# Patch embedding, rotary attention and soft mixture-of-experts over image and text tokens

A Trainium2 kernel in raw Bass, and a series of changes to it. Each change is traced through the code, then its result is given.

The kernel runs in phases: `embed` projects image patches, `attend` normalizes tokens and applies rotary attention per batch element, `dispatch` forms the softmax weights and accumulates slot inputs in `xacc`, `experts` applies the expert weights, and `combine` mixes their outputs back into the tokens. In each phase every engine has its own program, and counting semaphores order the engines. Tiles pass through double buffers or rings (`px`, `emb_sb`, `disp`, `x`), and a writer waits for a count which shows that the slot's last reader is done. Long loops are `Fori` loops whose wait counts are `Count` objects, linear in the trip index, and `val` turns them into the value to wait for. Operands are split into F32R high and low parts where a product needs more precision.

## The inputs

The reference program's inputs, by name, type and shape:

~~~text
x: float32 [32, 96, 96, 3]
txt: float32 [32, 77, 256]
L0_tok_W: float32 [256, 768]
L0_tok_b: float32 [256]
L0_attn_Wq: float32 [256, 256]
L0_attn_Wk: float32 [256, 256]
L0_attn_Wv: float32 [256, 256]
L0_attn_Wo: float32 [256, 256]
L0_ffn_phi_w: float32 [2048, 256]
L0_ffn_phi_b: float32 [2048]
L0_ffn_expert_w: float32 [64, 256, 256]
L0_ffn_expert_b: float32 [64, 256]
~~~

## The kernel

This version passes the check below. Parts that the changes do not touch are left out, as marked.

~~~python
import numpy as np
import concourse.bass as bass
from concourse import mybir
from contextlib import ExitStack
F32 = mybir.dt.float32
F32R = mybir.dt.float32r
ALU = mybir.AluOpType
ACT = mybir.ActivationFunctionType
AX_X = mybir.AxisListType.X
BATCH, PATCHES, WORDS, C = 32, 36, 77, 256
T = PATCHES + WORDS
TOKENS = BATCH * T
PDIM = 16 * 16 * 3
KP = PDIM // 128
KC = C // 128
HEADS, DH = 16, 16
EXPERTS, SLOTS = 64, 32
E = EXPERTS * SLOTS
EB = E // 128
EPB = 128 // SLOTS
EPS = 1e-5
CLIP_LO, CLIP_HI = -33000.0, 65000.0
GH = 4
GROUPS = HEADS // GH
TE = T + 1
FULL_TILES = TOKENS // 128
TAIL = TOKENS - FULL_TILES * 128
TILES = FULL_TILES + 1
TG = 4
class Count:
    def __init__(self, k, per, rest):
        self.k, self.per, self.rest = k, per, rest
    def __add__(self, n):
        return Count(self.k, self.per, self.rest + n)
    __radd__ = __add__
    def __sub__(self, n):
        return self + -n
    def __mul__(self, n):
        return Count(self.k, self.per * n, self.rest * n)
    __rmul__ = __mul__
def val(n):
    return n if isinstance(n, int) else n.k * n.per + n.rest
def head_of(g, j):
    return 8 * (g // 2) + 2 * j + g % 2
def embed(nc, patches, wt, bias_row, emb, loads):
    tiles = BATCH * PATCHES // 128
    with ExitStack() as ctx:
        sb = lambda name, shape, dt=F32: ctx.enter_context(nc.sbuf_tensor(f"embed_{name}", shape, dt))
        sem = lambda name: ctx.enter_context(nc.semaphore(f"embed_{name}"))
        px = sb("px", [128, 2, KP, 128])
        wt_sb = sb("wt_sb", [128, KP, C])
        bias = sb("tok_bias", [128, C])
        emb_sb = sb("emb_sb", [128, 2, C])
        raw = [sb(f"raw{n}", list(hi.shape)) for n, (_, hi, _) in enumerate(loads)]
        acc = [ctx.enter_context(nc.psum_tensor(f"embed_acc{i}", [128, C], F32)) for i in range(2)]
        px_in = [sem("px_in0"), sem("px_in1")]
        w_in, b_in = sem("tok_w_in"), sem("tok_b_in")
        raw_in = [sem(f"raw_in{n}") for n in range(len(loads))]
        hi_done, lo_done = sem("hi_done"), sem("lo_done")
        mm_done, emb_ready, emb_out = sem("emb_mm"), sem("emb_ready"), [sem("emb_out0"), sem("emb_out1")]
        block = ctx.enter_context(nc.Block())
        @block.sync
        def _(sp):
            sp.dma_start(wt_sb[:], wt).then_inc(w_in, 16)
            sp.dma_start(bias[:], bias_row.broadcast_to([128, C])).then_inc(b_in, 16)
            for t in range(tiles + 2):
                if t < tiles:
                    if t >= 2:
                        sp.wait_ge(mm_done, t - 1)
                    sp.dma_start(px[:, t % 2], patches[t]).then_inc(px_in[t % 2], 16)
                if t >= 2:
                    sp.wait_ge(emb_ready, t - 1)
                    sp.dma_start(emb[(t - 2) * 128:(t - 1) * 128, :], emb_sb[:, t % 2]).then_inc(emb_out[t % 2], 16)
            for i in range(2):
                sp.wait_ge(emb_out[i], 16 * ((tiles + 1 - i) // 2))
        @block.scalar
        def _(act):
            for n, (src, _, _) in enumerate(loads):
                act.dma_start(raw[n][:], src).then_inc(raw_in[n], 16)
            for n, (_, hi, _) in enumerate(loads):
                act.wait_ge(raw_in[n], 16)
                nc.scalar.activation(hi[:], raw[n][:], ACT.Copy).then_inc(hi_done, 1)
        @block.gpsimd
        def _(pool):
            for n, (_, hi, lo) in enumerate(loads):
                pool.wait_ge(hi_done, val(n + 1))
                nc.gpsimd.tensor_tensor(lo[:], raw[n][:], hi[:].bitcast(F32), ALU.subtract).then_inc(lo_done, 1)
            pool.wait_ge(lo_done, len(loads))
        @block.tensor
        def _(pe):
            pe.wait_ge(w_in, 16)
            for t in range(tiles):
                pe.wait_ge(px_in[t % 2], val(16 * (t // 2 + 1)))
                if t >= 2:
                    pe.wait_ge(emb_ready, val(t - 1))
                for k in range(KP):
                    last = nc.tensor.matmul(acc[t % 2][:], px[:, t % 2, k, :], wt_sb[:, k, :],
                                            start=k == 0, stop=k == KP - 1)
                last.then_inc(mm_done, 1)
        @block.vector
        def _(dve):
            dve.wait_ge(b_in, 16)
            for t in range(tiles):
                dve.wait_ge(mm_done, val(t + 1))
                if t >= 2:
                    dve.wait_ge(emb_out[t % 2], val(16 * (t // 2)))
                nc.vector.tensor_tensor(emb_sb[:, t % 2], acc[t % 2][:], bias[:], ALU.add).then_inc(emb_ready, 1)
def attend(nc, emb, txt, rope_cos, rope_sin, ident, wqk, wv, wo, h2):
    (wqk_hi, wqk_lo), (wv_hi, wv_lo), (wo_hi, wo_lo) = wqk, wv, wo
    with ExitStack() as ctx:
        sb = lambda name, shape, dt=F32: ctx.enter_context(nc.sbuf_tensor(f"attend_{name}", shape, dt))
        pb = lambda name, shape: ctx.enter_context(nc.psum_tensor(f"attend_{name}", shape, F32))
        sem = lambda name: ctx.enter_context(nc.semaphore(f"attend_{name}"))
# ... lines 114 to 147 left out
        h2_out = [sem("h2_out0"), sem("h2_out1")]
        consts = sem("consts")
        stats_ok, mv_ok, xn_ok = sem("stats_ok"), sem("mv_ok"), sem("xn_ok")
        var_ok, rstd_ok = sem("var_ok"), sem("rstd_ok")
        xt_ps_ok, xt_hi_ok, xt_lo_ok = sem("xt_ps_ok"), sem("xt_hi_ok"), sem("xt_lo_ok")
        qk_ok, rope_ok, turned_ok, hi_ok, lo_ok = sem("qk_ok"), sem("rope_ok"), sem("turned_ok"), sem("hi_ok"), sem("lo_ok")
        qkt_ps_ok, qkt_ok = sem("qkt_ps_ok"), sem("qkt_ok")
        v_ps_ok, v_ok = sem("v_ps_ok"), sem("v_ok")
        score_ok, max_ok, sub_ok, exp_ok = sem("score_ok"), sem("max_ok"), sem("sub_ok"), sem("exp_ok")
        pt_ps_ok, pt_ok, pv_ok, ot_ok = sem("pt_ps_ok"), sem("pt_ok"), sem("pv_ok"), sem("ot_ok")
        o_ps_ok, rz_ok, on_ok = sem("o_ps_ok"), sem("rz_ok"), sem("on_ok")
        ont_ps_ok, ont_hi_ok, ont_lo_ok = sem("ont_ps_ok"), sem("ont_hi_ok"), sem("ont_lo_ok")
        wo_ok, h2_ok = sem("wo_ok"), sem("h2_ok")
        block = ctx.enter_context(nc.Block())
        def steps(eng, step):
            straight = lambda b: step(b, lambda n: (b + n) // 2, b % 2, b + 2 < BATCH, b + 1 < BATCH and b >= -1,
                                      0 <= b < BATCH, b >= 1)
            for b in range(-2, 3):
                straight(b)
            with eng.Fori(0, (BATCH - 6) // 2) as k:
                for c in (3, 4):
                    step(Count(k, 2, c), lambda n, c=c: Count(k, 1, (c + n) // 2), c % 2, True, True, True, True)
            for b in range(BATCH - 3, BATCH + 1):
                straight(b)
        @block.sync
        def _(sp):
            sp.dma_start(cos[:], rope_cos).then_inc(tables_in, 16)
            sp.dma_start(sin[:], rope_sin).then_inc(tables_in, 16)
            def load(dst, ld, b, par):
                sp.dma_start(dst[par][0:PATCHES, :], emb[bass.ds(val(b * PATCHES), PATCHES), :]).then_inc(ld[par], 16)
                sp.dma_start(dst[par][PATCHES:T, :], txt[bass.ds(val(b * WORDS), WORDS), :]).then_inc(ld[par], 16)
            for b in range(2):
                load(h_in, h_ld, b, b)
            def step(b, half, par, projects, turns, scores, finishes):
                if projects:
                    sp.wait_ge(xn_ok, val(b + 3))
                    if not isinstance(b, int) or b + 4 < BATCH:
                        load(h_in, h_ld, b + 4, par)
                if scores:
                    if not isinstance(b, int) or b >= 2:
                        sp.wait_ge(h2_ok, val(b - 1))
                    load(h_res, hr_ld, b, par)
                if finishes:
                    sp.wait_ge(h2_ok, val(b))
                    sp.dma_start(h2[bass.ds(val((b - 1) * T), T), :], h_out[1 - par][:]).then_inc(h2_out[1 - par], 16)
            for b in (-2, -1, 0, 1):
                step(b, None, b % 2, True, True, b >= 0, b >= 1)
            with sp.Fori(0, (BATCH - 6) // 2) as k:
                for c in (2, 3):
                    step(Count(k, 2, c), None, c % 2, True, True, True, True)
            for b in range(BATCH - 4, BATCH + 1):
                step(b, None, b % 2, b + 2 < BATCH, True, b < BATCH, True)
            for i in range(2):
                sp.wait_ge(h2_out[i], 16 * (BATCH // 2))
        @block.vector
        def _(dve):
            dve.wait_ge(tables_in, 32)
            for i in range(2):
                nc.vector.memset(stack[i][:], 0.0)
                nc.vector.memset(qt[i][:].bitcast(F32), 0.0)
                nc.vector.memset(kt[i][:].bitcast(F32), 0.0)
                nc.vector.memset(vp[i][:], 0.0).then_inc(consts, 1)
            dve.wait_ge(consts, 2)
            for i in range(2):
                nc.vector.memset(vp[i][:, :, DH:DH + 1], 1.0)
            nc.vector.memset(eps[:], EPS)
            nc.vector.memset(power[:], -0.5).then_inc(consts, 1)
            def softmax_in(b, g):
                dve.wait_ge(score_ok, val(GROUPS * b + g + 1))
                nc.vector.reduce_max(smax[:, g % 2], p_score[g % 2][:, :, 0:T], AX_X).then_inc(max_ok, 1)
                dve.wait_ge(max_ok, val(GROUPS * b + g + 1))
                if g >= 2:
                    dve.wait_ge(pt_ps_ok, val(GROUPS * b + g - 1))
                elif not isinstance(b, int) or b >= 1:
                    dve.wait_ge(pt_ps_ok, val(GROUPS * b + g - 1))
                nc.vector.tensor_tensor(prob[g % 2][:], p_score[g % 2][:, :, 0:T],
                                        smax[:, g % 2].unsqueeze(2).broadcast_to([T, GH, T]),
                                        ALU.subtract).then_inc(sub_ok, 1)
            def step(b, half, par, projects, turns, scores, finishes):
                if projects:
                    dve.wait_ge(h_ld[par], val(32 * (half(2) + 1)))
                    nc.vector.bn_stats(stats[:], h_in[par][:]).then_inc(stats_ok, 1)
                    dve.drain()
                    nc.vector.bn_aggr(mv[:], stats[:]).then_inc(mv_ok, 1)
                if scores:
                    softmax_in(b, 0)
                if projects:
                    dve.wait_ge(rstd_ok, val(b + 3))
                    if not isinstance(b, int) or b >= 0:
                        dve.wait_ge(xt_ps_ok, val(b + 1))
                    nc.vector.tensor_scalar(xn[par][:], h_in[par][:], mv[:, 0:1], rstd[:], ALU.subtract,
                                            ALU.mult).then_inc(xn_ok, 1)
                if scores:
                    softmax_in(b, 1)
                if projects:
                    dve.wait_ge(xt_hi_ok, val(b + 3))
                    if not isinstance(b, int) or b >= 0:
                        dve.wait_ge(v_ps_ok, val(b + 1))
                    nc.vector.tensor_tensor(xt_lo[par][:], xt_ps, xt_hi[par][:].bitcast(F32),
                                            ALU.subtract).then_inc(xt_lo_ok, 1)
                if scores:
                    softmax_in(b, 2)
                if projects:
                    dve.wait_ge(qk_ok, val(b + 3))
                    if not isinstance(b, int) or b >= -1:
                        dve.wait_ge(turned_ok, val(b + 2))
                    qk3 = p_qk[:].rearrange("p (h d) -> p h d", d=DH)
                    nc.vector.tensor_tensor(rope_a[:], qk3, cos[:].unsqueeze(1).broadcast_to([T, 2 * HEADS, DH]),
                                            ALU.mult)
                    for e in range(2):
                        last = nc.vector.tensor_tensor(
                            rope_b[:].rearrange("p h (i e) -> p h i e", e=2)[:, :, :, e],
                            qk3.rearrange("p h (i e) -> p h i e", e=2)[:, :, :, 1 - e],
                            sin[:].rearrange("p (i e) -> p i e", e=2)[:, :, e].unsqueeze(1).broadcast_to(
                                [T, 2 * HEADS, DH // 2]), ALU.mult)
                    last.then_inc(rope_ok, 1)
                if scores:
                    softmax_in(b, 3)
                if finishes:
                    o_ps = p_misc[0:T, :].rearrange("p (g j d) -> p g j d", g=GROUPS, j=GH)
                    dve.wait_ge(o_ps_ok, val(b))
                    nc.vector.reciprocal(rz[:], o_ps[:, :, :, DH]).then_inc(rz_ok, 1)
                    dve.wait_ge(rz_ok, val(b))
                    if not isinstance(b, int) or b >= 2:
                        dve.wait_ge(ont_ps_ok, val(b - 1))
                    nc.vector.tensor_tensor(on[:], o_ps[:, :, :, 0:DH],
                                            rz[:].unsqueeze(3).broadcast_to([T, GROUPS, GH, DH]),
                                            ALU.mult).then_inc(on_ok, 1)
                    dve.wait_ge(ont_hi_ok, val(b))
                    if not isinstance(b, int) or b >= 2:
                        dve.wait_ge(wo_ok, val(b - 1))
                    nc.vector.tensor_tensor(ont_lo[:], xt_ps, ont_hi[:].bitcast(F32), ALU.subtract).then_inc(ont_lo_ok, 1)
                    dve.wait_ge(wo_ok, val(b))
                    dve.wait_ge(hr_ld[1 - par], val(32 * (half(-1) + 1)))
                    if not isinstance(b, int) or b >= 3:
                        dve.wait_ge(h2_out[1 - par], val(16 * half(-1)))
                    nc.vector.tensor_tensor(h_out[1 - par][:], p_v[:, 1, :], h_res[1 - par][:], ALU.add).then_inc(h2_ok, 1)
            steps(dve, step)
        @block.gpsimd
        def _(pool):
            pool.wait_ge(consts, 3)
            def step(b, half, par, projects, turns, scores, finishes):
                if projects:
                    pool.wait_ge(mv_ok, val(b + 3))
                    nc.gpsimd.tensor_tensor(mv[:, 1:2], mv[:, 1:2], eps[:], ALU.add).then_inc(var_ok, 1)
                    pool.wait_ge(var_ok, val(b + 3))
                    if not isinstance(b, int) or b >= -1:
                        pool.wait_ge(xn_ok, val(b + 2))
                    nc.gpsimd.tensor_tensor(rstd[:], mv[:, 1:2], power[:], ALU.pow).then_inc(rstd_ok, 1)
                    pool.wait_ge(rope_ok, val(b + 3))
                    if not isinstance(b, int) or b >= -1:
                        pool.wait_ge(hi_ok, val(2 * (b + 2)))
                    nc.gpsimd.tensor_tensor(turned[:], rope_a[:], rope_b[:], ALU.add).then_inc(turned_ok, 1)
                    for s, slot in ((0, 2), (1, 1)):
                        pool.wait_ge(hi_ok, val(2 * (b + 2) + s + 1))
                        nc.gpsimd.tensor_tensor(stack[par][:, s, :, slot * DH:(slot + 1) * DH].bitcast(F32R),
                                                turned[:, s * HEADS:(s + 1) * HEADS, :],
                                                stack[par][:, s, :, 0:DH], ALU.subtract).then_inc(lo_ok, 1)
            steps(pool, step)
            pool.wait_ge(lo_ok, 2 * BATCH)
        @block.scalar
        def _(act):
            act.wait_ge(consts, 3)
            def exp_group(b, g):
                act.wait_ge(sub_ok, val(GROUPS * b + g + 1))
                nc.scalar.activation(prob[g % 2][:], prob[g % 2][:], ACT.Exp, scale=DH ** -0.5).then_inc(exp_ok, 1)
            def keep_prob_t(b, g):
                act.wait_ge(pt_ps_ok, val(GROUPS * b + g + 1))
                if g >= 2 or not isinstance(b, int) or b >= 1:
                    act.wait_ge(pv_ok, val(GROUPS * b + g - 1))
                nc.scalar.activation(prob_t[g % 2][:], p_turn[g % 2][0:T], ACT.Copy).then_inc(pt_ok, 1)
            def keep_qkt(b, par, n):
                act.wait_ge(qkt_ps_ok, val(4 * (b + 1) + n + 1))
                if n == 0 and (not isinstance(b, int) or b >= 1):
                    act.wait_ge(score_ok, val(GROUPS * b))
                dst = (qt if n < 2 else kt)[1 - par]
                nc.scalar.activation(dst[:, 4 * (n % 2):4 * (n % 2) + 4, 0:T], p_turn[n % 2][:], ACT.Copy).then_inc(qkt_ok, 1)
            def step(b, half, par, projects, turns, scores, finishes):
                if scores:
                    exp_group(b, 0)
                    exp_group(b, 1)
                if projects:
                    act.wait_ge(xt_ps_ok, val(b + 3))
                    if not isinstance(b, int) or b >= 0:
                        act.wait_ge(v_ps_ok, val(b + 1))
                    nc.scalar.activation(xt_hi[par][:], xt_ps, ACT.Copy).then_inc(xt_hi_ok, 1)
                if scores:
                    keep_prob_t(b, 0)
                    keep_prob_t(b, 1)
                if turns:
                    keep_qkt(b, par, 0)
                    keep_qkt(b, par, 1)
                if scores:
                    exp_group(b, 2)
                    keep_prob_t(b, 2)
                if scores:
                    exp_group(b, 3)
                    keep_prob_t(b, 3)
                if turns:
                    keep_qkt(b, par, 2)
                    keep_qkt(b, par, 3)
                    act.wait_ge(v_ps_ok, val(b + 2))
                    if not isinstance(b, int) or b >= 1:
                        act.wait_ge(pv_ok, val(GROUPS * b))
                    nc.scalar.activation(vp[1 - par][:, :, 0:DH], p_v[:, 0, :].rearrange("p (h d) -> p h d", d=DH),
                                         ACT.Copy).then_inc(v_ok, 1)
                if projects:
                    act.wait_ge(turned_ok, val(b + 3))
                    if not isinstance(b, int) or b >= 0:
                        act.wait_ge(qkt_ps_ok, val(4 * (b + 1)))
                    for s, step_ in ((0, 1), (1, 2)):
                        dst = stack[par][:, s].rearrange("p h (r d) -> p h r d", d=DH)[:, :, 0:step_ + 1:step_, :]
                        src = turned[:, s * HEADS:(s + 1) * HEADS, :].unsqueeze(2).broadcast_to([T, HEADS, 2, DH])
                        nc.scalar.activation(dst.bitcast(F32R), src, ACT.Copy).then_inc(hi_ok, 1)
                if finishes:
                    act.wait_ge(ont_ps_ok, val(b))
                    if not isinstance(b, int) or b >= 2:
                        act.wait_ge(wo_ok, val(b - 1))
                    nc.scalar.activation(ont_hi[:], xt_ps, ACT.Copy).then_inc(ont_hi_ok, 1)
                if scores:
                    act.wait_ge(pv_ok, val(GROUPS * (b + 1)))
                    if not isinstance(b, int) or b >= 1:
                        act.wait_ge(o_ps_ok, val(b))
                    nc.scalar.activation(ot_sb[:], p_ot[:], ACT.Copy).then_inc(ot_ok, 1)
            steps(act, step)
        @block.tensor
        def _(pe):
            pe.wait_ge(consts, 3)
            def score(b, par, g):
                if g >= 2 or not isinstance(b, int) or b >= 1:
# ... lines 378 to 481 left out
def dispatch(nc, h2, phi, slot_bias, ident, xacc, ct_out):
    phi_hi, phi_lo = phi
    bias_rows, bias_ones = slot_bias
    with ExitStack() as ctx:
        sb = lambda name, shape, dt=F32: ctx.enter_context(nc.sbuf_tensor(f"dispatch_{name}", shape, dt))
        pb = lambda name, shape: ctx.enter_context(nc.psum_tensor(f"dispatch_{name}", shape, F32))
        sem = lambda name: ctx.enter_context(nc.semaphore(f"dispatch_{name}"))
        RING = 2 * TG
# ... lines 490 to 503 left out
        NB = 4
        XB = EXPERTS // NB
# ... lines 506 to 516 left out
        UNITS = EB // 2
        PER = UNITS // TG
        def steps(eng, step):
            straight = lambda t: step(t, lambda n: (t + n) // 2, t, TAIL if t == FULL_TILES else 128)
            for t in range(-1, TG):
# ... lines 522 to 527 left out
        static = lambda t: isinstance(t, int)
        def products_of(n, xc):
            return PER * (n - xc % TG) - UNITS
        def sums(t, c):
# ... lines 532 to 538 left out
        def _(sp):
# ... lines 540 to 548 left out
            def step(t, half, c, rows):
                if not static(t) or t + 3 < TILES:
                    if static(t) and t < 0:
                        sp.wait_ge(x_ok, 1)
                        load(2, 0)
                    else:
                        sp.wait_ge(x_ok, val(t + 2))
                        load(t + 3, (c + 3) % 2, TAIL if static(t) and t + 3 == FULL_TILES else 128)
                if not static(t) or t >= 1:
                    store(t - 1, (c + 1) % 2,
                          TAIL if static(t) and t - 1 == FULL_TILES else 128)
            for t in range(-1, TG):
                step(t, None, t, 128)
            with sp.Fori(0, (FULL_TILES - 2 * TG) // TG) as k:
                for c in range(TG, 2 * TG):
                    step(Count(k, TG, c), None, c, 128)
            for t in range(FULL_TILES - TG, FULL_TILES + 2):
                step(t, None, t, 128)
            sp.wait_ge(ct_st[0], 64 * ((TILES + 1) // 2))
            sp.wait_ge(ct_st[1], 64 * (TILES // 2))
        @block.vector
        def _(dve):
            for i in range(2):
                nc.vector.memset(xacc[:, i * EB // 2:(i + 1) * EB // 2, :], 0.0).then_inc(acc_ok, 1)
            nc.vector.memset(eps[:], EPS)
            nc.vector.memset(power[:], -0.5).then_inc(consts, 1)
            dve.wait_ge(acc_ok, 2)
            def norm(n, par, xc, rows, half):
                dve.wait_ge(h_ld[par], val(16 * (half + 1)))
                nc.vector.bn_stats(stats[0:rows], h_t[par][0:rows]).then_inc(stats_ok, 1)
                dve.drain()
                nc.vector.bn_aggr(mv[0:rows], stats[0:rows]).then_inc(mv_ok, 1)
            def norm_end(n, par, xc, rows):
                dve.wait_ge(rstd_ok, val(n + 1))
                if not static(n) or n >= 2:
                    dve.wait_ge(kept_ok, val(n - 1))
                    dve.wait_ge(xt_ps_ok, val(n - 1))
                nc.vector.tensor_scalar(xn[xc % 2][0:rows], h_t[par][0:rows], mv[0:rows, 0:1], rstd[0:rows],
                                        ALU.subtract, ALU.mult).then_inc(x_ok, 1)
            def keep_sum(s, u):
                dve.wait_ge(sum_ok, val(s + 1))
                nc.vector.tensor_tensor(xacc[:, 2 * u:2 * u + 2, :], p_sum[u % 2][:], xacc[:, 2 * u:2 * u + 2, :],
                                        ALU.add).then_inc(acc_ok, 1)
            def step(t, half, c, rows):
                live = not static(t) or 0 <= t < TILES
                more = not static(t) or t + 1 < TILES
                nrows = TAIL if static(t) and t + 1 == FULL_TILES else 128
                if live:
                    for b in range(NB):
                        dve.wait_ge(logit_ok, val(NB * t + b + 1))
                        nc.vector.reduce_max(dmax[0:rows, bank(b)], logits[0:rows, bank(b), :], AX_X).then_inc(dmax_ok, 1)
                        dve.wait_ge(dmax_ok, val(NB * t + b + 1))
                        if b == 0 and (not static(t) or t >= RING):
                            dve.wait_ge(acc_ok, val(products_of(t, c) + 2))
                        nc.vector.tensor_tensor(disp[c % RING][0:rows, bank(b), :], logits[0:rows, bank(b), :],
                                                dmax[0:rows, bank(b)].unsqueeze(2).broadcast_to([rows, XB, SLOTS]),
                                                ALU.subtract).then_inc(dsub_ok, 1)
                    nc.vector.reduce_max(cmax[0:rows], logits[0:rows].rearrange("p n s -> p s n"), AX_X).then_inc(cmax_ok, 1)
                    dve.wait_ge(cmax_ok, val(t + 1))
                    if not static(t) or t >= 2:
                        dve.wait_ge(ct_ps_ok, val(4 * (t - 1)))
                    for b in range(NB):
                        nc.vector.tensor_tensor(comb[c % 2][0:rows, bank(b), :], logits[0:rows, bank(b), :],
                                                cmax[0:rows].unsqueeze(1).broadcast_to([rows, XB, SLOTS]),
                                                ALU.subtract).then_inc(csub_ok, 1)
                if more:
                    norm(t + 1, (c + 1) % 2, c + 1, nrows, half(1))
                if live:
                    dve.wait_ge(dexp_ok, val(2 * (t + 1)))
                    if not static(t) or t >= 1:
                        dve.wait_ge(disp_ok, val(t))
                    nc.vector.reduce_sum(dsum[0:rows, 0], disp[c % RING][0:rows], AX_X).then_inc(dsum_ok, 1)
                if more:
                    norm_end(t + 1, (c + 1) % 2, c + 1, nrows)
                if live:
                    dve.wait_ge(dsum_ok, val(t + 1))
                    nc.vector.reciprocal(dsum[0:rows, 1], dsum[0:rows, 0]).then_inc(drec_ok, 1)
                    dve.wait_ge(cexp_ok, val(2 * (t + 1)))
                    if not static(t) or t >= 1:
                        dve.wait_ge(comb_ok, val(t))
                    nc.vector.reduce_sum(csum[0:rows, 0], comb[c % 2][0:rows].rearrange("p n s -> p s n"), AX_X).then_inc(csum_ok, 1)
                    dve.wait_ge(csum_ok, val(t + 1))
                    nc.vector.reciprocal(csum[0:rows, 1], csum[0:rows, 0]).then_inc(crec_ok, 1)
                if more:
                    dve.wait_ge(xt_hi_ok, val(t + 2))
                    nc.vector.tensor_tensor(xt_lo[:, :, 0:nrows], p_turn[0][:, 0:KC, 0:nrows],
                                            xt_hi[:, :, 0:nrows].bitcast(F32), ALU.subtract).then_inc(xt_lo_ok, 1)
                for s, u in sums(t, c):
                    keep_sum(s, u)
            steps(dve, step)
        @block.gpsimd
        def _(pool):
            pool.wait_ge(consts, 1)
            def step(t, half, c, rows):
                live = not static(t) or 0 <= t < TILES
                more = not static(t) or t + 1 < TILES
                nrows = TAIL if static(t) and t + 1 == FULL_TILES else 128
                if more:
                    pool.wait_ge(mv_ok, val(t + 2))
                    nc.gpsimd.tensor_tensor(mv[0:nrows, 1:2], mv[0:nrows, 1:2], eps[0:nrows], ALU.add).then_inc(var_ok, 1)
                    pool.wait_ge(var_ok, val(t + 2))
                    nc.gpsimd.tensor_tensor(rstd[0:nrows], mv[0:nrows, 1:2], power[0:nrows], ALU.pow).then_inc(rstd_ok, 1)
                if live:
                    pool.wait_ge(drec_ok, val(t + 1))
                    d = disp[c % RING][0:rows]
                    nc.gpsimd.tensor_tensor(d, d, dsum[0:rows, 1].unsqueeze(2).broadcast_to([rows, EXPERTS, SLOTS]),
                                            ALU.mult).then_inc(disp_ok, 1)
                    pool.wait_ge(crec_ok, val(t + 1))
                    m = comb[c % 2][0:rows]
                    nc.gpsimd.tensor_tensor(m, m, csum[0:rows, 1].unsqueeze(1).broadcast_to([rows, EXPERTS, SLOTS]),
                                            ALU.mult).then_inc(comb_ok, 1)
            steps(pool, step)
        @block.scalar
        def _(act):
            def step(t, half, c, rows):
                live = not static(t) or 0 <= t < TILES
                more = not static(t) or t + 1 < TILES
                nrows = TAIL if static(t) and t + 1 == FULL_TILES else 128
                two = lambda i: slice(2 * i * XB, 2 * (i + 1) * XB)
                if live:
                    for i in range(2):
                        act.wait_ge(dsub_ok, val(NB * t + 2 * i + 2))
                        d = disp[c % RING][0:rows, two(i), :]
                        nc.scalar.activation(d, d, ACT.Exp).then_inc(dexp_ok, 1)
                    for i in range(2):
                        act.wait_ge(csub_ok, val(NB * t + 2 * i + 2))
                        m = comb[c % 2][0:rows, two(i), :]
                        nc.scalar.activation(m, m, ACT.Exp).then_inc(cexp_ok, 1)
                if not static(t) or t >= 1:
                    prow = TAIL if static(t) and t - 1 == FULL_TILES else 128
                    for q in range(4):
                        act.wait_ge(ct_ps_ok, val(4 * (t - 1) + q + 1))
                        if q == 0 and (not static(t) or t >= 3):
                            act.wait_ge(ct_st[(c + 1) % 2], val(64 * half(-1)))
                        nc.scalar.activation(ct[(c + 1) % 2][:, 4 * q:4 * q + 4, 0:prow], p_turn[q % 2][:, :, 0:prow],
                                             ACT.Copy).then_inc(ct_ok, 1)
                if more:
                    act.wait_ge(xt_ps_ok, val(t + 2))
                    if not static(t) or t >= 0:
                        act.wait_ge(logit_ok, val(NB * (t + 1)))
                    nc.scalar.activation(xt_hi[:, :, 0:nrows], p_turn[0][:, 0:KC, 0:nrows], ACT.Copy).then_inc(xt_hi_ok, 1)
                if live:
                    act.wait_ge(x_ok, val(t + 1))
                    if not static(t) or t >= RING:
                        act.wait_ge(acc_ok, val(products_of(t, c) + 2))
                    nc.scalar.activation(x[c % RING][0:rows], xn[c % 2][0:rows], ACT.Copy).then_inc(kept_ok, 1)
            steps(act, step)
        @block.tensor
        def _(pe):
            def step(t, half, c, rows):
                live = not static(t) or 0 <= t < TILES
                more = not static(t) or t + 1 < TILES
                nrows = TAIL if static(t) and t + 1 == FULL_TILES else 128
                if live:
                    pe.wait_ge(xt_lo_ok, val(t + 1))
                    for b in range(NB):
                        if not static(t) or t >= 1:
# ... lines 706 to 714 left out
                if not static(t) or t >= 1:
                    prow = TAIL if static(t) and t - 1 == FULL_TILES else 128
                    pe.wait_ge(comb_ok, val(t))
                    flat = comb[(c + 1) % 2][0:prow].rearrange("p n s -> p (n s)")
# ... lines 719 to 741 left out
                for m, (s, u) in enumerate(sums(t, c)):
# ... lines 743 to 747 left out
                    if m == 0:
                        pe.wait_ge(disp_ok, val(FULL_TILES + 1 if tail else t - c % TG))
                        pe.wait_ge(kept_ok, val(FULL_TILES + 1 if tail else t - c % TG))
                    pe.wait_ge(acc_ok, val(s + 1))
                    for i in range(2):
                        e = 2 * u + i
                        for n_th, d in enumerate(tiles):
                            last = nc.tensor.matmul(p_sum[u % 2][:, i, :],
                                                    disp[d][0:n].rearrange("p n s -> p (n s)")[:, 128 * e:128 * e + 128],
                                                    x[d][0:n], start=n_th == 0, stop=n_th == len(tiles) - 1)
                    last.then_inc(sum_ok, 1)
            steps(pe, step)
def experts(nc, xacc, wexp, ebias, ident, y_hi, y_lo):
    with ExitStack() as ctx:
        sb = lambda name, shape, dt=F32: ctx.enter_context(nc.sbuf_tensor(f"experts_{name}", shape, dt))
        pb = lambda name, shape: ctx.enter_context(nc.psum_tensor(f"experts_{name}", shape, F32))
        sem = lambda name: ctx.enter_context(nc.semaphore(f"experts_{name}"))
        RING = 8
# ... lines 766 to 788 left out
        def _(dve):
            nc.vector.memset(power[:], -0.5).then_inc(consts, 1)
            nc.vector.tensor_scalar(xacc[:], xacc[:], CLIP_LO, CLIP_HI, ALU.max, ALU.min).then_inc(clip_ok, 1)
            dve.wait_ge(clip_ok, 1)
            for i in range(EB):
                nc.vector.bn_stats(stats[:, i], xacc[:, i]).then_inc(stats_ok, 1)
            dve.wait_ge(stats_ok, EB)
            for i in range(EB):
                nc.vector.bn_aggr(mv[:, i], stats[:, i]).then_inc(mv_ok, 1)
            dve.wait_ge(rstd_ok, 1)
            for i in range(EB):
# ... lines 800 to 802 left out
            for i in range(EB):
                dve.wait_ge(y_ps_ok, i + 1)
                if i >= 2:
                    dve.wait_ge(lo_ok, i - 1)
                nc.vector.tensor_tensor(y[:, i % 2], p_y[i % 2][:], eb[:, i], ALU.add).then_inc(y_ok, 1)
        @block.gpsimd
        def _(pool):
            pool.wait_ge(consts, 1)
            pool.wait_ge(mv_ok, EB)
            nc.gpsimd.tensor_scalar(mv[:, :, 1], mv[:, :, 1], EPS, None, ALU.add).then_inc(var_ok, 1)
            pool.wait_ge(var_ok, 1)
            nc.gpsimd.tensor_tensor(rstd[:], mv[:, :, 1], power[:], ALU.pow).then_inc(rstd_ok, 1)
            for i in range(EB):
                pool.wait_ge(hi_ok, i + 1)
                nc.gpsimd.tensor_tensor(y_lo[:, i], y[:, i % 2], y_hi[:, i].bitcast(F32), ALU.subtract).then_inc(lo_ok, 1)
            pool.wait_ge(lo_ok, EB)
        @block.scalar
# ... lines 820 to 854 left out
def combine(nc, ct_in, h2, y_hi, y_lo, out):
    with ExitStack() as ctx:
        sb = lambda name, shape, dt=F32: ctx.enter_context(nc.sbuf_tensor(f"combine_{name}", shape, dt))
        sem = lambda name: ctx.enter_context(nc.semaphore(f"combine_{name}"))
        RING = 4
# ... lines 860 to 864 left out
        p_o = [ctx.enter_context(nc.psum_tensor(f"combine_p_o{i}", [128, C], F32)) for i in range(2)]
# ... lines 866 to 868 left out
        static = lambda t: isinstance(t, int)
        def steps(eng, step):
            for t in range(RING):
                step(t, 0, t, 128)
            with eng.Fori(0, FULL_TILES // RING - 1) as k:
                for c in range(RING):
                    step(Count(k, RING, RING + c), Count(k, 1, 1), c, 128)
            step(FULL_TILES, FULL_TILES // RING, 0, TAIL)
        @block.sync
        def _(sp):
            def step(t, turn, c, rows):
                if not static(t) or t >= RING:
                    sp.wait_ge(lo_ok, val(t - RING + 1))
                sp.dma_start(raw[c][:, :, 0:rows], ct_in[bass.ds(val(t * 128), 128), :, 0:rows]).then_inc(ld[c], 16)
                if not static(t) or t >= RING:
                    sp.wait_ge(o_ok, val(t - RING + 1))
                sp.dma_start(h_t[c][0:rows], h2[bass.ds(val(t * 128), rows), :]).then_inc(h_ld[c], 16)
            steps(sp, step)
        @block.scalar
        def _(act):
            def step(t, turn, c, rows):
                act.wait_ge(ld[c], val(16 * (turn + 1)))
                if not static(t) or t >= 2:
                    act.wait_ge(mm_ok, val(t - 1))
                nc.scalar.activation(hi[c % 2][:, :, 0:rows], raw[c][:, :, 0:rows], ACT.Copy).then_inc(hi_ok, 1)
            steps(act, step)
        @block.vector
        def _(dve):
            def finish(t, turn, c, rows):
                dve.wait_ge(mm_ok, val(t + 1))
                dve.wait_ge(h_ld[c], val(16 * (turn + 1)))
                if not static(t) or t >= 2:
                    dve.wait_ge(st[c % 2], val(16 * (2 * turn + c // 2)))
                nc.vector.tensor_tensor(o[c % 2][0:rows], p_o[c % 2][0:rows], h_t[c][0:rows], ALU.add).then_inc(o_ok, 1)
            def step(t, turn, c, rows):
                dve.wait_ge(hi_ok, val(t + 1))
                if not static(t) or t >= 2:
                    dve.wait_ge(mm_ok, val(t - 1))
                nc.vector.tensor_tensor(lo[c % 2][:, :, 0:rows], raw[c][:, :, 0:rows], hi[c % 2][:, :, 0:rows].bitcast(F32),
                                        ALU.subtract).then_inc(lo_ok, 1)
                if not static(t) or t >= 1:
                    finish(t - 1, turn if c else turn - 1, (c - 1) % RING, 128)
# ... lines 911 to 914 left out
            def step(t, turn, c, rows):
                pool.wait_ge(o_ok, val(t + 1))
                pool.dma_start(out[bass.ds(val(t * 128), rows), :], o[c % 2][0:rows]).then_inc(st[c % 2], 16)
# ... lines 918 to 922 left out
            def step(t, turn, c, rows):
                pe.wait_ge(lo_ok, val(t + 1))
                if not static(t) or t >= 2:
                    pe.wait_ge(o_ok, val(t - 1))
                n = 0
                for a, y in ((hi, y_hi), (hi, y_lo), (lo, y_hi)):
                    for e in range(EB):
                        last = nc.tensor.matmul(p_o[c % 2][0:rows], a[c % 2][:, e, 0:rows], y[:, e, :],
                                                start=n == 0, stop=n == 3 * EB - 1)
                        n += 1
                last.then_inc(mm_ok, 1)
            steps(pe, step)
def program(nc, patches, txt, wt, tok_b, wqk, wv, wo, phi, phi_b, wexp, ebias, rope_cos, rope_sin, identity, out):
    emb = nc.dram_tensor("emb", (BATCH * PATCHES, C), F32, kind="Internal").ap()
    h2 = nc.dram_tensor("h2", (TOKENS, C), F32, kind="Internal").ap()
    ct = nc.dram_tensor("combine_t", (TILES * 128, EB, 128), F32, kind="Internal").ap()
    def parts(ctx, name, shape):
        return [ctx.enter_context(nc.sbuf_tensor(f"{name}_{part}", shape, F32R)) for part in ("hi", "lo")]
    with nc.sbuf_tensor("ident", [128, 128], F32) as ident, nc.sbuf_tensor("xacc", [128, EB, C], F32) as xacc:
        with ExitStack() as slots:
            phi_parts = parts(slots, "phi", [128, KC, E])
            bias_rows = slots.enter_context(nc.sbuf_tensor("bias_rows", [64, E], F32R))
            bias_ones = slots.enter_context(nc.sbuf_tensor("bias_ones", [64, 128], F32R))
# ... lines 946 to 958 left out
def load_constants(nc, identity, ident, phi_b, bias_rows, bias_ones):
    with (nc.sbuf_tensor("bias_raw", [64, E], F32) as raw, nc.semaphore("in_ok") as in_ok,
          nc.semaphore("hi_ok") as hi_ok, nc.semaphore("zero_ok") as zero_ok, nc.semaphore("lo_ok") as lo_ok,
          nc.sbuf_tensor("bias_hi", [64, E], F32R) as hi, nc.Block() as block):
        @block.sync
        def _(sp):
            sp.dma_start(ident[:], identity).then_inc(in_ok, 16)
            sp.dma_start(raw[:], phi_b.broadcast_to([64, E])).then_inc(in_ok, 16)
# ... lines 967 to 977 left out
def kernel(x, txt, L0_tok_W, L0_tok_b, L0_attn_Wq, L0_attn_Wk, L0_attn_Wv, L0_attn_Wo, L0_ffn_phi_w, L0_ffn_phi_b,
# ... lines 979 to 1004 left out
    args = {n: nc.dram_tensor(n, v.shape, mybir.dt.from_np(v.dtype), kind="ExternalInput").ap() for n, v in arrays.items()}
    out = nc.dram_tensor("out", (TOKENS, C), F32, kind="ExternalOutput").ap()
# ... lines 1007 to 1010 left out
~~~

## The check

Each version is built for the chip and then run in the instruction-level simulator with its race detector on. The run must end, and the outputs must be finite and agree with the reference within bounds. A version can fail by a data race (a PSUM bank conflict among them), a semaphore race, a deadlock, NaN or inf, wrong values, a read of memory that it has not written, or a refusal by the build. The simulator fills memory that was never written with NaN and refuses most reads of bytes that still belong to an earlier tile.

## Change 1, to the kernel above

~~~diff
--- before.py
+++ after.py
@@ -63,14 +63,13 @@
         def _(sp):
             sp.dma_start(wt_sb[:], wt).then_inc(w_in, 16)
             sp.dma_start(bias[:], bias_row.broadcast_to([128, C])).then_inc(b_in, 16)
-            for t in range(tiles + 2):
-                if t < tiles:
-                    if t >= 2:
-                        sp.wait_ge(mm_done, t - 1)
-                    sp.dma_start(px[:, t % 2], patches[t]).then_inc(px_in[t % 2], 16)
+            for t in range(tiles):
                 if t >= 2:
-                    sp.wait_ge(emb_ready, t - 1)
-                    sp.dma_start(emb[(t - 2) * 128:(t - 1) * 128, :], emb_sb[:, t % 2]).then_inc(emb_out[t % 2], 16)
+                    sp.wait_ge(mm_done, val(t - 1))
+                sp.dma_start(px[:, t % 2], patches[t]).then_inc(px_in[t % 2], 16)
+            for t in range(tiles):
+                sp.wait_ge(emb_ready, val(t + 1))
+                sp.dma_start(emb[t * 128:(t + 1) * 128, :], emb_sb[:, t % 2]).then_inc(emb_out[t % 2], 16)
             for i in range(2):
                 sp.wait_ge(emb_out[i], 16 * ((tiles + 1 - i) // 2))
         @block.scalar
~~~

In `embed`, the sync engine's single interleaved loop becomes two loops, one that issues every `px` load and a later one that issues every `emb` store. Two things are to be checked: whether each store reads `emb_sb[:, t % 2]` after the add of its own tile and before that half is overwritten, and whether every load's wait on `mm_done` can be met before any store raises `emb_out`.

The store of tile `t` follows `sp.wait_ge(emb_ready, val(t + 1))`, and each add raises `emb_ready` by 1 in tile order, so the add of tile `t` has completed. The next write of that half is the add of tile `t + 2`, whose wait on `emb_out[t % 2]` asks for `t // 2 + 1` stores, tile `t`'s included. Each store reads its own tile.

`tiles` is 32 * 36 / 128 = 9, and all nine loads now stand ahead of the first store. Loads 2 to 5 ask for `mm_done` 1 to 4. The matmuls of tiles 2 and 3 need `emb_ready` 1 and 2, which the adds of tiles 0 and 1 give without any store, so `mm_done` reaches 4.

Load 6 asks for `mm_done` 5, the matmuls of tile 4. Those wait for `emb_ready` 3, the add of tile 2. That add waits for `emb_out[0]` at 16, the store of tile 0. That store stands in the second loop, behind load 6. Sync, tensor and vector engines wait in a circle, a deadlock.

Verdict: it deadlocks.

Result: the version deadlocked.

~~~text
DeadlockException: Deadlock detected!
simulate(): machine quiescent with 30 timeline(s) still parked — deadlock:
  Core 0: PE waits for DVE, DVE waits for SP, SP waits for PE.
  The program has branches, so an instruction said to be still to come may never run.
  Core 0: PE is stuck at I-179 (Matmult, kernel.py:96): embed_emb_ready (Sem115) is 2 and must be >= 3. DVE I-226 (TensorTensor, kernel.py:106) would add 1, but DVE is stuck at it; 6 more instructions would add to it.
  Core 0: DVE is stuck at I-226 (TensorTensor, kernel.py:106): embed_emb_out0 (Sem116) is 0 and must be >= 16. SP I-100 (DMACopy, kernel.py:72) would add 16, but comes 3 instructions after I-94, where SP
~~~

## Change 2, to the kernel above

~~~diff
--- before.py
+++ after.py
@@ -570,13 +570,12 @@
         def _(dve):
             for i in range(2):
                 nc.vector.memset(xacc[:, i * EB // 2:(i + 1) * EB // 2, :], 0.0).then_inc(acc_ok, 1)
-            nc.vector.memset(eps[:], EPS)
             nc.vector.memset(power[:], -0.5).then_inc(consts, 1)
             dve.wait_ge(acc_ok, 2)
             def norm(n, par, xc, rows, half):
                 dve.wait_ge(h_ld[par], val(16 * (half + 1)))
                 nc.vector.bn_stats(stats[0:rows], h_t[par][0:rows]).then_inc(stats_ok, 1)
-                dve.drain()
+                dve.wait_ge(stats_ok, val(n + 1))
                 nc.vector.bn_aggr(mv[0:rows], stats[0:rows]).then_inc(mv_ok, 1)
             def norm_end(n, par, xc, rows):
                 dve.wait_ge(rstd_ok, val(n + 1))
~~~

In `dispatch`, the vector engine's memset of `eps` is removed, and the `dve.drain()` between `bn_stats` and `bn_aggr` becomes a wait on `stats_ok`. Two things are to be checked: whether `stats_ok` at `n + 1` shows that the `bn_stats` of tile `n` has written `stats`, and whether every element of `eps` that the gpsimd add to `mv` reads has been written.

Each call of `norm` issues one `bn_stats` with `.then_inc(stats_ok, 1)`, and step `t` calls it for `n = t + 1`, beginning with `t = -1`. The `bn_stats` of tile `n` therefore brings `stats_ok` to `n + 1`. The Trainium skill's page on PSUM states that an increment attached to an engine instruction fires on that instruction's completion, so `bn_aggr` starts with `stats` written. This place holds.

Ahead of step -1 gpsimd passes `pool.wait_ge(consts, 1)`, because the memset of `power` still raises `consts`. In that step, after `mv_ok` reaches 1, it adds `eps[0:nrows]` to `mv[0:nrows, 1:2]` with `nrows` = 128. The vector setup now writes the two halves of `xacc` and `power`. The deleted line was its write of `eps`, and the vector, gpsimd and scalar programs of `dispatch` hold no other.

All 128 values of `eps` are read unwritten, and no count guards them. In the simulator those bytes are NaN or still belong to an earlier tensor, so the first such add is refused. A chip would add leftover bytes to the variance.

Verdict: it reads memory that it has not written, or goes out of bounds.

Result: the version read memory that it had not written, or went out of bounds.

~~~text
RuntimeError: Attempt to read data for sbuf tensor dispatch_eps (id: 84) accessed memory that's potentially conflicting with
  - wo_hi (line 939, 
~~~

## Change 3, to the kernel above

~~~diff
--- before.py
+++ after.py
@@ -690,7 +690,7 @@
                 if live:
                     act.wait_ge(x_ok, val(t + 1))
                     if not static(t) or t >= RING:
-                        act.wait_ge(acc_ok, val(products_of(t, c) + 2))
+                        act.wait_ge(sum_ok, val(products_of(t, c)))
                     nc.scalar.activation(x[c % RING][0:rows], xn[c % 2][0:rows], ACT.Copy).then_inc(kept_ok, 1)
             steps(act, step)
         @block.tensor
~~~

In `dispatch`, the scalar engine's copy into `x` now waits on `sum_ok` at `products_of(t, c)` where it waited on `acc_ok` at that count plus 2. Two things are to be checked: whether `sum_ok` at that count shows that every matmul reading the old `x[c % RING]` has finished, and whether the two counts differ by exactly the 2 that the `xacc` memsets add to `acc_ok`.

A unit of the tensor engine's last loop multiplies `disp[d]` by `x[d]` over the tiles of a group and puts `.then_inc(sum_ok, 1)` on its last matmul. The Trainium skill's TensorE page states that matmuls start and complete in program order, so `sum_ok` at P shows units 0 to P - 1 finished. `UNITS` is 16 // 2 = 8 and `PER` is 2. For `t` = 8 to 11 `products_of` gives 2 * 8 - 8 = 8, the eight units of tiles 0 to 3, whose slots 0 to 3 are rewritten with `RING` = 8. The old `x` has been read.

`acc_ok` gets two increments from the memsets of `xacc`, then one from each `keep_sum`, which first waits for `sum_ok` at `s + 1`. So `acc_ok` at P + 2 stood for the same units 0 to P - 1, and the offset is exactly 2.

The new wait no longer implies that the adds have read `p_sum`. The copy writes only `x`, and `p_sum` keeps its own guard, `pe.wait_ge(acc_ok, val(s + 1))`. Since `sum_ok` leads `acc_ok`, the wait opens no later.

Verdict: it passes the check.

Result: the version passed the check.

## Change 4, to the kernel above

~~~diff
--- before.py
+++ after.py
@@ -599,7 +599,7 @@
                         nc.vector.reduce_max(dmax[0:rows, bank(b)], logits[0:rows, bank(b), :], AX_X).then_inc(dmax_ok, 1)
                         dve.wait_ge(dmax_ok, val(NB * t + b + 1))
                         if b == 0 and (not static(t) or t >= RING):
-                            dve.wait_ge(acc_ok, val(products_of(t, c) + 2))
+                            dve.wait_ge(sum_ok, val(products_of(t, c)))
                         nc.vector.tensor_tensor(disp[c % RING][0:rows, bank(b), :], logits[0:rows, bank(b), :],
                                                 dmax[0:rows, bank(b)].unsqueeze(2).broadcast_to([rows, XB, SLOTS]),
                                                 ALU.subtract).then_inc(dsub_ok, 1)
~~~

In `dispatch`, the vector engine's wait before it rewrites a `disp` slot moves from `acc_ok` at `products_of(t, c) + 2` to `sum_ok` at `products_of(t, c)`. Two things are to be checked: whether `sum_ok` at that count shows that every matmul reading the old `disp[c % RING]` has finished, and whether the tensor engine can reach that count without a later `keep_sum` of the vector engine.

Each unit's matmuls read `disp[d]`, and the last of them raises `sum_ok`; matmuls complete in program order, so count P covers every matmul of units 0 to P - 1. With `PER` = 2 and `UNITS` = 8, `products_of` gives 8 for `t` = 8 to 11, the eight units of tiles 0 to 3. Slots 0 to 3 of the eight-slot ring are those rewritten. Count P is also what `acc_ok` at P + 2 stood for, two memsets plus P calls of `keep_sum`.

Unit `s` waits for `acc_ok` at `s + 1`, two memsets plus `keep_sum` 0 to `s - 2`, so count P needs `keep_sum` only up to P - 3. The replaced wait drew on `keep_sum` calls ahead of it in this same vector queue, P of them, each already past its own wait on `sum_ok`. The new count is therefore met on arrival.

`keep_sum` also reads back the `xacc` it wrote eight units before. Unit `s` raised `sum_ok` only after `acc_ok` at `s + 1`, which covers that write, so this order does not rest on the moved wait.

Verdict: it passes the check.

Result: the version passed the check.

## Change 5, on top of change 3

This one passes the check and is taken as given; a later change starts from it.

~~~diff
--- before.py
+++ after.py
@@ -39,7 +39,10 @@
         return Count(self.k, self.per * n, self.rest * n)
     __rmul__ = __mul__
 def val(n):
-    return n if isinstance(n, int) else n.k * n.per + n.rest
+    if isinstance(n, int):
+        return n
+    assert n.rest >= 0
+    return n.k * n.per + n.rest
 def head_of(g, j):
     return 8 * (g // 2) + 2 * j + g % 2
 def embed(nc, patches, wt, bias_row, emb, loads):
@@ -162,10 +165,10 @@
         def steps(eng, step):
             straight = lambda b: step(b, lambda n: (b + n) // 2, b % 2, b + 2 < BATCH, b + 1 < BATCH and b >= -1,
                                       0 <= b < BATCH, b >= 1)
-            for b in range(-2, 3):
+            for b in (-2, -1, 0):
                 straight(b)
-            with eng.Fori(0, (BATCH - 6) // 2) as k:
-                for c in (3, 4):
+            with eng.Fori(0, (BATCH - 4) // 2) as k:
+                for c in (1, 2):
                     step(Count(k, 2, c), lambda n, c=c: Count(k, 1, (c + n) // 2), c % 2, True, True, True, True)
             for b in range(BATCH - 3, BATCH + 1):
                 straight(b)
@@ -599,7 +602,7 @@
                         nc.vector.reduce_max(dmax[0:rows, bank(b)], logits[0:rows, bank(b), :], AX_X).then_inc(dmax_ok, 1)
                         dve.wait_ge(dmax_ok, val(NB * t + b + 1))
                         if b == 0 and (not static(t) or t >= RING):
-                            dve.wait_ge(acc_ok, val(products_of(t, c) + 2))
+                            dve.wait_ge(sum_ok, val(products_of(t, c)))
                         nc.vector.tensor_tensor(disp[c % RING][0:rows, bank(b), :], logits[0:rows, bank(b), :],
                                                 dmax[0:rows, bank(b)].unsqueeze(2).broadcast_to([rows, XB, SLOTS]),
                                                 ALU.subtract).then_inc(dsub_ok, 1)
~~~

## Change 6, on top of change 5

~~~diff
--- before.py
+++ after.py
@@ -213,7 +213,6 @@
             dve.wait_ge(consts, 2)
             for i in range(2):
                 nc.vector.memset(vp[i][:, :, DH:DH + 1], 1.0)
-            nc.vector.memset(eps[:], EPS)
             nc.vector.memset(power[:], -0.5).then_inc(consts, 1)
             def softmax_in(b, g):
                 dve.wait_ge(score_ok, val(GROUPS * b + g + 1))
@@ -230,7 +229,7 @@
                 if projects:
                     dve.wait_ge(h_ld[par], val(32 * (half(2) + 1)))
                     nc.vector.bn_stats(stats[:], h_in[par][:]).then_inc(stats_ok, 1)
-                    dve.drain()
+                    dve.wait_ge(stats_ok, val(b + 3))
                     nc.vector.bn_aggr(mv[:], stats[:]).then_inc(mv_ok, 1)
                 if scores:
                     softmax_in(b, 0)
@@ -292,7 +291,7 @@
             def step(b, half, par, projects, turns, scores, finishes):
                 if projects:
                     pool.wait_ge(mv_ok, val(b + 3))
-                    nc.gpsimd.tensor_tensor(mv[:, 1:2], mv[:, 1:2], eps[:], ALU.add).then_inc(var_ok, 1)
+                    nc.gpsimd.tensor_scalar(mv[:, 1:2], mv[:, 1:2], EPS, None, ALU.add).then_inc(var_ok, 1)
                     pool.wait_ge(var_ok, val(b + 3))
                     if not isinstance(b, int) or b >= -1:
                         pool.wait_ge(xn_ok, val(b + 2))
~~~

In `attend`, the memset of `eps` is removed, the gpsimd add to `mv[:, 1:2]` takes `EPS` as an immediate, and a wait on `stats_ok` replaces `dve.drain()`. Two things are to be checked: whether `stats_ok` at `b + 3` shows that the current step's `bn_stats` has written `stats` before `bn_aggr`, and whether the gpsimd `tensor_scalar` gives `pow` the same sum with no reader of `eps` left.

The vector engine issues one `bn_stats` per step with `projects`, beginning with `b` = -2, and each carries `.then_inc(stats_ok, 1)`. The one of step `b` brings the count to `b + 3`: 1 at -2, 3 at 0. In the loop `b + 3` has a `rest` of 4 or 5, so `val`'s assertion holds. The wait names an instruction just ahead in the same queue, so it can always be met, and `bn_aggr` starts after `stats` is written.

gpsimd now adds the immediate `EPS`, 1e-5, to `mv[:, 1:2]`; the deleted memset had filled `eps` with that same constant. `experts` issues the same form, `nc.gpsimd.tensor_scalar(mv[:, :, 1], mv[:, :, 1], EPS, None, ALU.add)`. The result still raises `var_ok`, and `pool.wait_ge(var_ok, val(b + 3))` still stands ahead of `ALU.pow`, which gets the same sum.

The add was the use of `eps` in gpsimd's program, and the vector and scalar programs read none. The memset of `power` keeps its increment, so `consts` reaches 2 + 1 = 3, which gpsimd, scalar and tensor engines wait for at their start.

Verdict: it passes the check.

Result: the version passed the check.

## Change 7, to the kernel above

~~~diff
--- before.py
+++ after.py
@@ -210,7 +210,6 @@
             dve.wait_ge(consts, 2)
             for i in range(2):
                 nc.vector.memset(vp[i][:, :, DH:DH + 1], 1.0)
-            nc.vector.memset(eps[:], EPS)
             nc.vector.memset(power[:], -0.5).then_inc(consts, 1)
             def softmax_in(b, g):
                 dve.wait_ge(score_ok, val(GROUPS * b + g + 1))
@@ -227,7 +226,7 @@
                 if projects:
                     dve.wait_ge(h_ld[par], val(32 * (half(2) + 1)))
                     nc.vector.bn_stats(stats[:], h_in[par][:]).then_inc(stats_ok, 1)
-                    dve.drain()
+                    dve.wait_ge(stats_ok, val(b + 3))
                     nc.vector.bn_aggr(mv[:], stats[:]).then_inc(mv_ok, 1)
                 if scores:
                     softmax_in(b, 0)
~~~

In `attend`, the vector engine's memset of `eps` is removed, and the `dve.drain()` between `bn_stats` and `bn_aggr` becomes a wait on `stats_ok`. Two things are to be checked: whether the `eps` operand of the gpsimd add to `mv[:, 1:2]` is written before it is read, and whether `stats_ok` at `b + 3` counts the `bn_stats` of the same step.

gpsimd starts with `pool.wait_ge(consts, 3)`. The vector setup still gives that count: 1 for each of the two memsets of `vp[i][:]` to 0.0 and 1 for the memset of `power`. In step `b` = -2 it waits for `mv_ok` at 1 and issues the add of `mv[:, 1:2]` and `eps[:]`. The deleted line was the vector engine's write of `eps`, and the vector, gpsimd and scalar programs of `attend` hold no other. So `eps` is read before any write, and `consts` cannot reveal it, because it counts other memsets.

Each step with `projects` issues one `bn_stats`, from `b` = -2 on, so the one of step `b` brings `stats_ok` to `b + 3`. Its increment fires on completion, and `bn_aggr` reads finished `stats`. This place holds, and it lets the first step reach the add.

The bytes of `eps` are NaN in the simulator or still belong to an earlier tensor, so gpsimd's first add is refused. On a chip the variance would take in leftover bytes, and `rstd` would depend on them for each batch element.

Verdict: it reads memory that it has not written, or goes out of bounds.

Result: the version read memory that it had not written, or went out of bounds.

~~~text
RuntimeError: Attempt to read data for sbuf tensor attend_eps (id: 40) accessed memory that's potentially conflicting with
  - embed_wt_sb (line 48, 
~~~
